# A change to a kernel

A Trainium2 kernel in raw Bass. Each change is traced through the code before it is run; then its result is given, and at the end why.

## The inputs

The reference program's inputs, by name, type and shape:

~~~text
x: float32 [8, 512, 512]
condB_theta: float32 [8]
condB_phi: float32 [8]
condB_t: float32 [8]
condB_safetyscore: float32 [8]
condB_gatescore: float32 [8]
L1_cond_W1: float32 [128, 512]
L1_cond_b1: float32 [512]
L1_cond_W2: float32 [512, 512]
L1_cond_b2: float32 [512]
L1_cond_Wsc: float32 [512, 512]
L1_cond_bsc: float32 [512]
L1_cond_Wsh: float32 [512, 512]
L1_cond_bsh: float32 [512]
L1_cond_gamma: float32 [512, 512]
L1_cond_beta: float32 [512, 512]
L1_cond_W_in: float32 [512, 512]
L1_cond_b_in: float32 [512]
L1_cond_W_out: float32 [512, 512]
L1_cond_b_out: float32 [512]
L2_cond_U: float32 [512, 32]
L2_cond_V: float32 [512, 32]
L2_cond_safety_bias: float32 [512]
L2_cond_gate_w1: float32 [128, 512]
L2_cond_gate_b1: float32 [128]
L2_cond_gate_w2: float32 [1, 128]
L2_cond_gate_b2: float32 [1]
L2_cond_resp_w: float32 [512, 32]
L2_cond_resp_b: float32 [512]
L3_cond_Wq: float32 [512, 512]
L3_cond_bq: float32 [512]
L3_cond_Wk: float32 [512, 512]
L3_cond_bk: float32 [512]
L3_cond_Wv: float32 [512, 512]
L3_cond_bv: float32 [512]
L3_cond_Wo: float32 [512, 512]
L3_cond_bo: float32 [512]
L3_cond_W1: float32 [512, 2048]
L3_cond_b1: float32 [2048]
L3_cond_W2: float32 [2048, 512]
L3_cond_b2: float32 [512]
L3_cond_gamma1: float32 [512]
L3_cond_beta1: float32 [512]
L3_cond_gamma2: float32 [512]
L3_cond_beta2: float32 [512]
~~~

## The kernel

This version passes the check below. Parts that the changes do not touch are left out, as marked.

~~~python
import itertools
from contextlib import ExitStack
import numpy as np
import concourse.bass as bass
import concourse.mybir as mybir
from concourse.alu_op_type import AluOpType as ALU
F32 = mybir.dt.float32
F32R = mybir.dt.float32r
ACT = mybir.ActivationFunctionType
P = 128
B, S, D = 8, 512, 512
J = D // P
# ... lines 13 to 16 left out
R = 32
FF = 2048
M = FF // P
PAIRS = B // 2
LN_EPS = 1e-5
GS_EPS = 1e-8
MASKED = -1e30
INV_SQRT_DH = float(1.0 / np.sqrt(DH))
TWO_PI = 2.0 * np.pi
TWO_PI_1 = 6.28125
TWO_PI_2 = float(np.float32(np.round((TWO_PI - TWO_PI_1) * 2.0**21) / 2.0**21))
TWO_PI_3 = float(TWO_PI - TWO_PI_1 - TWO_PI_2)
ROUND = 12582912.0
SIN_MAX = 3.1415925
SMALLS = [
    ("t", B), ("theta", B), ("phi", B), ("safety", B), ("gate", B), ("freq", 1),
    ("quarter", 5 * B), ("half_pi", 5 * B), ("t_b1", J), ("t_b2", J), ("b_sc", J), ("b_sh", J),
    ("b_in", J), ("b_out", J), ("gate_b1", 1), ("gate_w2", 1), ("gate_b2", 1), ("safety_bias", J),
    ("resp_b", J), ("bq", G), ("bk", G), ("bv", G), ("bo", J), ("b1", M), ("b2", J),
    ("gamma1", J), ("beta1", J), ("gamma2", J), ("beta2", J),
]
SMALL_AT, _n = {}, 0
for _name, _width in SMALLS:
    SMALL_AT[_name] = (_n, _width)
    _n += _width
N_SMALLS = _n
CT, ST_, NST, CP, SP_, NSP, SCALE, SHIFT = 0, 1, 2, 3, 4, 5, 6, 6 + J
N_PA = 6 + 2 * J
STRENGTH, GATE, GATE_1, GB2 = 0, 1, 2, 3
N_PB = 3 + J
def small(smalls, name, col=None):
    at, width = SMALL_AT[name]
    return smalls[:, at:at + width] if col is None else smalls[:, at + col:at + col + 1]
def aligned(address):
    return -(-address // 32) * 32
def sample_at(ap, b):
    return ap[bass.ds(b, 1), :, :, :].rearrange("b p j t -> (b p) j t")
def three_pass(pe, out, hi_lo_pairs, start=True, stop=True):
    n = len(hi_lo_pairs)
    for k, (w_hi, w_lo, x_hi, x_lo) in enumerate(hi_lo_pairs):
        pe.matmul(out, w_hi, x_hi, start=start and k == 0, stop=False)
        pe.matmul(out, w_hi, x_lo, start=False, stop=False)
        last = pe.matmul(out, w_lo, x_hi, start=False, stop=stop and k == n - 1)
    return last
def wait_apart(eng, sem, value, waited):
    eng.wait_ge(sem, value)
    eng.sem_inc(waited, 1)
SEQ = [(0, 0)] + [block for b in range(B) for block in ([(0, b + 1)] if b + 1 < B else []) + [(1, b)]]
AT = {block: n for n, block in enumerate(SEQ)}
XSLOTS, ZSLOTS, HSLOTS, PSLOTS = 4, 3, 3, 6
QKV_HI, QKV_LO = (0, 2, 5), (1, 3, 4)
MEAN_OF = 1.0 / (S * D)
STATS = ([[(1, 0, 0), (1, 1, 3)], [(2, 0, 0), (2, 1, 3), (3, 0, 5), (3, 1, 7)]]
         + [[(n + 2, 0, (0, 4)[n % 2]), (n + 2, 1, (3, 7)[n % 2])] for n in range(2, 2 * B - 3)]
         + [[], [(2 * B - 1, 0, 0), (2 * B - 1, 1, 3)], []])
def modulation_phase(nc, io, keep, psum):
    smalls, ident, pa = keep["smalls"], keep["ident"], keep["pa"]
    with ExitStack() as ctx:
        def sb(name, shape, dt=F32):
            return ctx.enter_context(nc.sbuf_tensor("a_" + name, shape, dt))
        def sem(name):
            return nc.alloc_semaphore("a_" + name)
        flat = lambda a: a.rearrange("p j s -> p (j s)")
        x = [keep["samples"][:, 0, :, :], keep["samples"][:, 1, :, :], keep["tokens"][:], keep["result"][:]]
        z = [sb(f"z{n}", [P, J, S])[:] for n in range(ZSLOTS)]
        z2 = z[2]
        third = sb("hl", [P, 2 * J, S], F32R)
        hi, lo = ([a[:, J * part:J * (part + 1), :] for a in (keep["normed"], keep["stack"][0], third)] for part in range(2))
        angle, turns, sines = sb("angle", [P, 5 * B]), sb("turns", [P, 5 * B]), sb("sines", [P, 5 * B])
        wt1 = keep["raw"][:, 5, 2, :].rearrange("p (j k) -> p j k", j=J)
        junk = flat(keep["raw"][:, 5, 0:2, :]).bitcast(mybir.dt.bfloat16)
        wt2, wsc, wsh = (keep["raw"][:, n, :, :].rearrange("p j (a k) -> p j a k", a=J) for n in range(3))
        h1, h2, pick = sb("h1", [P, J, DH]), sb("h2", [P, J, DH]), sb("pick", [P, B])
        spread_out = [z2[:, n, :] for n in range(3)]
        raw_in, raw_out = keep["raw"][:, 3, :, :], keep["raw"][:, 4, :, :]
        w_hi = [keep["w_in_hi"], keep["w_out_hi"]]
        w_lo = [keep["w_in_lo"], keep["w_out_lo"]]
        whole = lambda w: w[:].rearrange("p j a k -> p (j a k)") if not isinstance(w, bass.AP) else w.rearrange("p j a k -> p (j a k)")
        to_nmean, to_var = (keep["raw"][:, 5, 3, n * P:(n + 1) * P] for n in range(2))
        sums, ssq = sb("sums", [P, 2 * B, J]), sb("ssq", [P, 2 * B])
        nmean, var, inv = sb("nmean", [P, 2 * B]), sb("var", [P, 2 * B]), sb("inv", [P, 2 * B])
        eps = sb("eps", [P, 1])
# ... lines 99 to 105 stand in the diff
        x_ld, stored = ([sem(f"{n}{s}") for s in range(XSLOTS)] for n in ("x_ld", "stored"))
        ident_made, consts_made = sem("ident_made"), sem("consts_made")
        angles, mlp_act = sem("angles"), sem("mlp_act")
        t_full, h2_set, pa_made = sem("t_full"), sem("h2_set"), sem("pa_made")
        out_act, out_dve = sem("out_act"), sem("out_dve")
        w_hi_set, w_lo_set = sem("w_hi_set"), sem("w_lo_set")
        cross, rotated = sem("cross"), sem("rotated")
        mean_full, nmean_set, squared, var_full, inv_set = (sem(n) for n in ("mean_full", "nmean_set", "squared", "var_full", "inv_set"))
# ... lines 114 to 121 stand in the diff
        def freed(eng, u):
            st, b = SEQ[u // J]
            eng.wait_ge((biased, result)[st], J * b + u % J + 1)
        block = ctx.enter_context(nc.Block())
        @block.sync
        def _(sp):
            sp.dma_start(smalls[:], io["smalls"]).then_inc(small_ld, 16)
            sp.dma_start(gs_x[:], io["uv"]).then_inc(uv_ld, 16)
            sp.dma_start(wt1, io["t_w1"]).then_inc(tw_ld[0], 16)
            sp.dma_start(x[0], sample_at(io["x"], 0)).then_inc(x_ld[0], 16)
            sp.dma_start(wt2, io["t_w2"]).then_inc(tw_ld[1], 16)
            sp.dma_start(wsc, io["w_sc"]).then_inc(tw_ld[2], 16)
            sp.dma_start(wsh, io["w_sh"]).then_inc(tw_ld[3], 16)
            sp.dma_start(keep["gamma_t"][:], io["gamma_t"]).then_inc(gamma_ld, 16)
            sp.dma_start(keep["beta_t"][:], io["beta_t"]).then_inc(beta_ld, 16)
            sp.dma_start(raw_in, io["w_in"]).then_inc(win_ld, 16)
            sp.dma_start(x[1], sample_at(io["x"], 1)).then_inc(x_ld[1], 16)
            sp.dma_start(raw_out, io["w_out"]).then_inc(wout_ld, 16)
            for b in (2, 3):
                sp.dma_start(x[b], sample_at(io["x"], b)).then_inc(x_ld[b], 16)
            sp.wait_ge(t_full, 5)
            sp.wait_ge(w_lo_set, 2)
            for n, w in enumerate(("wq", "wk", "wv")):
                sp.dma_start(keep["raw"][:, QKV_LO[n], :, :], io[w]).then_inc(keep["w_ld"][n], 16)
            for b in range(B):
                s = b % XSLOTS
                sp.wait_ge(result, J * (b + 1))
                sp.dma_start(sample_at(io["x1"], b), x[s]).then_inc(stored[s], 16)
                if b + XSLOTS < B:
                    sp.wait_ge(stored[s], 16)
                    sp.dma_start(x[s], sample_at(io["x"], b + XSLOTS)).then_inc(x_ld[s], 16)
            for s in range(XSLOTS):
                sp.wait_ge(stored[s], 16 * (B // XSLOTS))
        @block.gpsimd
        def _(pool):
            pool.memset(to_nmean, -MEAN_OF).then_inc(consts_made, 1)
            pool.memset(to_var, MEAN_OF).then_inc(consts_made, 1)
            pool.memset(eps[:], LN_EPS / MEAN_OF / P).then_inc(consts_made, 1)
            pool.memset(h1[:], 0.0)
            pool.memset(h2[:], 0.0).then_inc(consts_made, 1)
# ... lines 162 to 168 stand in the diff
                pool.wait_ge(var_set, n + 1)
                pool.tensor_tensor(inv[:, n:n + 1], var[:, n:n + 1], keep["minus_half"][:, 0:1], ALU.pow).then_inc(inv_set, 1)
            pool.memset(ident[:], 0.0).then_inc(ident_made, 1)
            pool.memset(keep["minus_half"][:], -0.5).then_inc(consts_made, 1)
            pool.wait_ge(consts_made, 5)
            pool.wait_ge(ident_made, 1)
            pool.affine_select(out=ident[:], in_=ident[:], compare_op=ALU.not_equal, fill=1.0, base=0,
                               pattern=[[-1, P]], channel_multiplier=1).then_inc(ident_made, 1)
            pool.wait_ge(ident_made, 2)
            pool.tensor_tensor(pick[:], ident[:, 0:B], ident[:, DH:DH + B], ALU.add).then_inc(ident_made, 1)
            for j in (2, 3):
                pool.wait_ge(ident_made, j + 1)
                pool.tensor_tensor(pick[:], pick[:], ident[:, j * DH:j * DH + B], ALU.add).then_inc(ident_made, 1)
            pool.wait_ge(ident_made, 5)
            pool.tensor_tensor(gs_t, ident[0:2 * R, 0:R], ident[0:2 * R, R:2 * R], ALU.add).then_inc(gs_t_made, 1)
            pool.wait_ge(gs_t_made, 2)
# ... lines 185 to 194 stand in the diff
                    gs_lengths()
                    deviation(first)
                gs_lengths(3 if k else 1)
                if second is not None:
                    deviation(second)
                gs_lengths(1 if k else 0)
        @block.vector
        def _(dve):
            done, left = [0], iter(range(R))
            def chain(ins):
                done[0] += 1
                ins.then_inc(angles, 1)
                dve.wait_ge(angles, done[0])
            def gs_first():
# ... lines 209 to 236 stand in the diff
                c = (CT, CP)[half]
                dve.wait_ge(x_ld[s], 16 * (b // XSLOTS + 1))
                dve.wait_ge(cross, J * b + 2 * half + 2)
                xs = flat(x[s][:, 2 * half:2 * half + 2, :])
                dve.scalar_tensor_tensor(xs, xs, pa[:, b, c:c + 1], flat(z[n % ZSLOTS][:, 2 * half:2 * half + 2, :]),
                                         ALU.mult, ALU.add, accum_out=sums[:, n, half:half + 1]).then_inc(rotated, 1)
            def mean(n):
                width = (2, J)[SEQ[n][0]]
                dve.wait_ge(mean_full, n + 1)
                dve.tensor_reduce(nmean[:, n:n + 1], stat_bank[:, 0:width], mybir.AxisListType.X, ALU.add).then_inc(nmean_set, 1)
            def centre(n):
                st, b = SEQ[n]
                src = z[n % ZSLOTS] if st else x[b % XSLOTS]
                dve.wait_ge(nmean_set, n + 1)
                if st:
                    dve.wait_ge(squared, n + 1)
                else:
                    dve.wait_ge(rotated, 2 * b + 2)
                for half in range(2):
                    at = slice(2 * half, 2 * half + 2)
                    dve.scalar_tensor_tensor(flat(z[n % ZSLOTS][:, at, :]), flat(src[:, at, :]), nmean[:, n:n + 1],
                                             flat(keep["gamma_t"][:, at, :]), ALU.add, ALU.mult).then_inc(centred, 1)
            def spread(n):
                dve.wait_ge(var_full, n + 1)
                dve.tensor_copy(var[:, n:n + 1], stat_bank[:, J:J + 1]).then_inc(var_set, 1)
            def shift(n, *halves):
                dve.wait_ge(inv_set, n + 1)
                for half in halves or (0, 1):
                    zs = flat(z[n % ZSLOTS][:, 2 * half:2 * half + 2, :])
                    dve.wait_ge(centred, 2 * n + half + 1)
                    dve.scalar_tensor_tensor(zs, zs, inv[:, n:n + 1], flat(keep["beta_t"][:, 2 * half:2 * half + 2, :]),
                                             ALU.mult, ALU.add).then_inc(shifted, 1)
            def low(n, *halves):
                for half in halves or (0, 1):
                    at = slice(2 * half, 2 * half + 2)
                    dve.wait_ge(hi_set, J * n + 2 * half + 2)
                    dve.tensor_tensor(flat(lo[n % HSLOTS][:, at, :]), flat(z[n % ZSLOTS][:, at, :]),
                                      flat(hi[n % HSLOTS][:, at, :]).bitcast(F32), ALU.subtract).then_inc(lo_set, 1)
            def finish(b, jo):
                dve.wait_ge(product, J * AT[1, b] + jo + 1)
                xs = x[b % XSLOTS][:, jo, :]
                dve.scalar_tensor_tensor(xs, bank(J * AT[1, b] + jo), small(smalls, "b_out", jo), xs, ALU.add, ALU.add,
                                         accum_out=keep["pooled"][:, b, jo:jo + 1]).then_inc(result, 1)
            def weight_split(k, raw):
                dve.tensor_copy(whole(w_hi[k]), raw).then_inc(w_hi_set, 1)
                weight_low(k, whole(w_lo[k]), raw, whole(w_hi[k]))
            def weight_low(k, out, raw, high):
                dve.wait_ge(w_hi_set, k + 1)
                dve.tensor_tensor(out, raw, high.bitcast(F32), ALU.subtract).then_inc(w_lo_set, 1)
            dve.wait_ge(small_ld, 16)
            dve.tensor_scalar(angle[:, 0:B], small(smalls, "t"), 5000.0, small(smalls, "freq"), ALU.mult, ALU.mult)
            dve.tensor_copy(angle[:, B:2 * B], small(smalls, "theta"))
            dve.tensor_copy(angle[:, 2 * B:3 * B], small(smalls, "theta"))
            dve.tensor_copy(angle[:, 3 * B:4 * B], small(smalls, "phi"))
            chain(dve.tensor_copy(angle[:, 4 * B:5 * B], small(smalls, "phi")))
            chain(dve.scalar_tensor_tensor(turns[:], angle[:], 1.0 / TWO_PI, small(smalls, "quarter"), ALU.mult, ALU.add))
            chain(dve.tensor_scalar(turns[:], turns[:], ROUND, None, ALU.add))
            chain(dve.tensor_scalar(turns[:], turns[:], -ROUND, None, ALU.add))
            for step in (TWO_PI_1, TWO_PI_2, TWO_PI_3):
                chain(dve.scalar_tensor_tensor(angle[:], turns[:], -step, angle[:], ALU.mult, ALU.add))
            chain(dve.tensor_tensor(angle[:], angle[:], small(smalls, "half_pi"), ALU.add))
            chain(dve.tensor_scalar(angle[:], angle[:], SIN_MAX, -SIN_MAX, ALU.min, ALU.max))
            dve.wait_ge(mlp_act, 1)
            sine = lambda k: sines[:, k * B:(k + 1) * B]
            dve.tensor_copy(pa[:, :, ST_], sine(1))
            dve.tensor_scalar(pa[:, :, NST], sine(1), -1.0, None, ALU.mult)
            dve.tensor_copy(pa[:, :, CT], sine(2))
            dve.tensor_copy(pa[:, :, SP_], sine(3))
            dve.tensor_scalar(pa[:, :, NSP], sine(3), -1.0, None, ALU.mult)
            dve.tensor_copy(pa[:, :, CP], sine(4)).then_inc(angles, 1)
            dve.wait_ge(angles, 10)
            rotate(0, 0)
            dve.wait_ge(t_full, 3)
            dve.wait_ge(consts_made, 4)
            dve.tensor_tensor(h2[:, :, 0:B], t_bank(0)[:, 0:J * B].rearrange("p (j b) -> p j b", j=J),
                              small(smalls, "t_b2").unsqueeze(2).to_broadcast([P, J, B]), ALU.add).then_inc(h2_set, 1)
            rotate(0, 1)
            mean(0)
            dve.wait_ge(t_full, 4)
            dve.tensor_copy(spread_out[2], t_bank(3)).then_inc(out_dve, 1)
            dve.wait_ge(gamma_ld, 16)
            centre(0)
            spread(0)
            dve.wait_ge(t_full, 5)
            for k, col, b_name in ((0, SCALE, "b_sc"), (1, SHIFT, "b_sh")):
                dve.tensor_tensor(pa[:, :, col:col + J].rearrange("p b j -> p j b"),
                                  t_bank(k)[:, 0:J * B].rearrange("p (j b) -> p j b", j=J),
                                  small(smalls, b_name).unsqueeze(2).to_broadcast([P, J, B]), ALU.add).then_inc(pa_made, 1)
            dve.wait_ge(beta_ld, 16)
            shift(0)
            dve.wait_ge(win_ld, 16)
            weight_split(0, flat(raw_in))
            low(0)
            rotate(1, 0)
            rotate(1, 1)
            mean(1)
            centre(1)
            spread(1)
            shift(1)
            dve.wait_ge(wout_ld, 16)
            weight_split(1, flat(raw_out))
            low(1)
            gs_first()
            for k in range(B + 1):
                first, second = AT.get((1, k)), AT.get((0, k + 2))
                prev = AT.get((0, k + 1)) if k else None
                if prev is not None:
                    shift(prev, 0)
                if first is not None:
                    mean(first)
                if prev is not None:
                    shift(prev, 1)
                if first is not None:
                    gs_step()
                    centre(first)
                    spread(first)
                if k:
                    finish(k - 1, 0)
# ... lines 355 to 363 stand in the diff
                    low(prev, 1)
                if first is not None:
                    shift(first, 1)
                if k:
                    finish(k - 1, 1)
                    gs_step()
                if k == B - 1:
                    low(first)
                if k:
                    finish(k - 1, 2)
                if k and second is not None:
                    rotate(k + 2, 0)
                    rotate(k + 2, 1)
                if k:
                    finish(k - 1, 3)
                    gs_step()
                if first is not None and second is not None or k == B - 2:
                    low(first, 0)
                if second is not None:
                    mean(second)
                    centre(second)
                if first is not None and second is not None or k == B - 2:
                    low(first, 1)
                if second is not None:
                    spread(second)
                if k:
                    gs_step()
        @block.scalar
        def _(act):
            def crosses(b, half):
                n, s = AT[0, b], b % XSLOTS
                act.wait_ge(x_ld[s], 16 * (b // XSLOTS + 1))
                if n >= ZSLOTS:
                    act.wait_ge(lo_set, 2 * (n - ZSLOTS + 1))
                for j, c in ((0, ST_), (1, NST)) if half == 0 else ((2, SP_), (3, NSP)):
                    act.activation(z[n % ZSLOTS][:, j, :], x[s][:, j ^ 1, :], ACT.Copy, scale=pa[:, b, c:c + 1]).then_inc(cross, 1)
            def squares(n):
                st, b = SEQ[n]
                act.wait_ge(nmean_set, n + 1)
                if st == 0:
                    act.wait_ge(rotated, 2 * b + 2)
                else:
                    act.wait_ge(biased, J * (b + 1))
                act.activation(junk, flat(z[n % ZSLOTS] if st else x[b % XSLOTS]), ACT.Square, bias=nmean[:, n:n + 1],
                               accum_out=ssq[:, n:n + 1]).then_inc(squared, 1)
            def silu_high(n, j):
                b, zs = SEQ[n][1], z[n % ZSLOTS][:, j, :]
                act.wait_ge(shifted, 2 * n + j // 2 + 1)
                act.activation(zs, zs, ACT.Silu, bias=pa[:, b, SHIFT + j:SHIFT + j + 1],
                               scale=pa[:, b, SCALE + j:SCALE + j + 1]).then_inc(silu, 1)
                act.wait_ge(silu, J * n + j + 1)
                if j == 0 and n >= HSLOTS:
                    act.wait_ge(product, J * (n - HSLOTS + 1))
                act.activation(hi[n % HSLOTS][:, j, :], zs, ACT.Copy).then_inc(hi_set, 1)
            def bias(b, jo):
                n = AT[1, b]
                act.wait_ge(product, J * AT[0, b] + jo + 1)
                if jo == 0 and n >= ZSLOTS:
                    act.wait_ge(lo_set, 2 * (n - ZSLOTS + 1))
                act.activation(z[n % ZSLOTS][:, jo, :], bank(J * AT[0, b] + jo), ACT.Identity, bias=small(smalls, "b_in", jo),
                               accum_out=sums[:, n, jo:jo + 1]).then_inc(biased, 1)
            act.wait_ge(angles, 9)
            act.activation(sines[:], angle[:], ACT.Sin).then_inc(mlp_act, 1)
            act.wait_ge(t_full, 1)
            act.wait_ge(consts_made, 4)
            for j in range(J):
                ins = act.activation(h1[:, j, 0:B], t_bank(0)[:, j * B:(j + 1) * B], ACT.Silu, bias=small(smalls, "t_b1", j))
            ins.then_inc(mlp_act, 1)
            act.wait_ge(angles, 10)
            crosses(0, 0)
            act.wait_ge(t_full, 2)
            act.activation(spread_out[0], t_bank(1), ACT.Copy).then_inc(out_act, 1)
            crosses(0, 1)
            act.wait_ge(t_full, 4)
            act.activation(spread_out[1], t_bank(2), ACT.Copy).then_inc(out_act, 1)
            squares(0)
            act.wait_ge(pa_made, 2)
            for j in range(J):
                silu_high(0, j)
            crosses(1, 0)
# ... lines 444 to 481 left out
        def _(pe):
            def mean(n):
# ... lines 484 to 490 left out
                width = (2, J)[st]
                pe.matmul(stat_bank[:, 0:width], to_nmean, sums[:, n, 0:width], start=True, stop=True).then_inc(mean_full, 1)
# ... lines 493 to 496 left out
            def gs_products():
# ... lines 498 to 502 left out
                last.then_inc(gs_full, 1)
# ... lines 504 to 565 left out
KEYS_AT = {0: 0, 1: S, 3: 2 * S - P, 2: 2 * S}
# ... lines 567 to 614 left out
def attention_phase(nc, io, keep, psum):
    smalls, ident, pb, pooled = keep["smalls"], keep["ident"], keep["pb"], keep["pooled"]
    with ExitStack() as ctx:
        def sb(name, shape, dt=F32):
            return ctx.enter_context(nc.sbuf_tensor("b_" + name, shape, dt))
        def sem(name):
            return ctx.enter_context(nc.semaphore("b_" + name))
# ... lines 622 to 693 left out
        def turn_out(eng, m, k, taken):
# ... lines 695 to 698 left out
            at, width = KEYS_AT[tiles[0]], S // len(heads)
            out = turned[:, heads[0]:heads[-1] + 1, at:at + width]
# ... lines 701 to 705 left out
        def _(sp):
# ... lines 707 to 714 left out
            def stack_rows(n):
# ... lines 716 to 718 left out
                for h in range(HG):
                    for row, (a, step) in enumerate(((1, 1), (0, 2), (1, 2))):
                        sp.dma_start(stack[n % 2][row * DH:(row + 1) * DH, 2 * h:2 * h + 2, :].bitcast(F32),
# ... lines 722 to 769 left out
        def _(pool):
# ... lines 771 to 774 left out
            for n in range(3):
                pool.wait_ge(qkv_hi_set, n + 1)
                pool.tensor_tensor(qkv_lo[n], qkv_raw[n], qkv_hi[n].bitcast(F32), ALU.subtract).then_inc(qkv_lo_set, 1)
            def prepare_rstd(b):
                pool.wait_ge(mv_set, T * (b + 1))
                pool.tensor_scalar(var[:], mv[:, :, 1], LN_EPS, None, ALU.add).then_inc(var_set, 1)
                pool.wait_ge(var_set, b + 1)
                pool.tensor_tensor(rstd[:], var[:], keep["minus_half"][:], ALU.pow).then_inc(rstd_set, 1)
            def spread_recs(n):
# ... lines 784 to 786 left out
                pool.tensor_copy(rec_rows, recs[:].rearrange("p h t -> p t h").unsqueeze(3).to_broadcast([P, T, HG, DH])).then_inc(rec_spread, 1)
            def split(b, j):
# ... lines 789 to 794 left out
                pool.tensor_tensor(by_tile(xl[:, j, :]), scaled(b, j), by_tile(xh[:, j, :].bitcast(F32)), ALU.subtract).then_inc(xl_set, 1)
# ... lines 796 to 810 left out
        def _(dve):
# ... lines 812 to 814 left out
            dve.tensor_tensor(coefs, keep["gs_state"][:, 1, :], keep["gs_inv"][:], ALU.mult).then_inc(u_set, 1)
# ... lines 816 to 818 left out
            dve.tensor_scalar(gate_w2, ident[:], 0.0, small(smalls, "gate_w2"), ALU.mult, ALU.add).then_inc(gate_dve, 1)
            dve.wait_ge(row_ld, 16 * 6)
            dve.tensor_tensor(row_f, row_f, row_add, ALU.add).then_inc(row_made, 1)
# ... lines 822 to 826 left out
            dve.tensor_tensor(row_lo, row_f, row_hi, ALU.subtract).then_inc(row_made, 1)
            dve.wait_ge(row_made, 3)
            dve.tensor_scalar(row_lo, row_lo, ident[3 * R:3 * R + 2, 3 * R + 1:3 * R + 2], None, ALU.mult).then_inc(row_made, 1)
# ... lines 830 to 835 left out
            dve.scalar_tensor_tensor(steer[3 * R:3 * R + 2, :, :].rearrange("r j k -> r (j k)"), row_hi,
                                     ident[3 * R:3 * R + 2, 3 * R:3 * R + 1], row_lo, ALU.mult, ALU.add).then_inc(row_made, 1)
# ... lines 838 to 843 left out
            dve.tensor_tensor(strength[:], strength[:], mod[:], ALU.mult).then_inc(gate_dve, 1)
# ... lines 845 to 850 left out
            dve.tensor_tensor(flat_steer[2 * R:3 * R, :], psum[2 * R:3 * R, 6, :], flat_steer[2 * R:3 * R, :].bitcast(F32),
                              ALU.subtract).then_inc(steer_dve, 1)
            dve.wait_ge(gate_dve, 3)
            def result_constants():
                for j in range(J):
                    dve.tensor_scalar(pb[:, :, GB2 + j], small(smalls, "gate"), small(smalls, "b2", j), None, ALU.mult)
                dve.tensor_copy(pb[:, :, GATE], small(smalls, "gate"))
                dve.tensor_scalar(pb[:, :, GATE_1], small(smalls, "gate"), -1.0, None, ALU.add)
            def max_unit(n, u):
# ... lines 860 to 866 left out
                for t in tiles:
                    width = P * (t + 1)
                    got = sc(n, u)[:, at:at + width]
                    last = dve.tensor_tensor_reduce(got, got, mask[:, S - width:S], -INV_SQRT_DH, -2.0 * MASKED, ALU.add, ALU.min,
                                                    mx[n % 2][:, h, t:t + 1])
                    at += width
                last.then_inc(s_dve, 1)
            def qk_low(b, g, m):
                name = ("qk"[m], b, g)
                dve.wait_ge(qk_hi, 2 * (G * b + g) + m + 1)
                dve.scalar_tensor_tensor(qk[:, 3 * m, :].bitcast(F32R), pj(name), bias[m][:, g:g + 1], qk[:, 1 + m, :],
                                         ALU.add, ALU.subtract).then_inc(pj_dve, 1)
            def p_low(b):
                dve.wait_ge(p_hi, b + 1)
                dve.tensor_tensor(psb[R:2 * R, :], pj(("p", b, 0))[R:2 * R, :], psb[R:2 * R, :].bitcast(F32),
                                  ALU.subtract).then_inc(pj_dve, 1)
            def steered(b, j):
                wait_full(dve, ("st", b, j))
                dve.scalar_tensor_tensor(x[:, j, :], pj(("st", b, j)), pb[:, b, STRENGTH:STRENGTH + 1], x[:, j, :], ALU.mult,
                                         ALU.add).then_inc(pj_dve, 1)
# ... lines 887 to 891 left out
            def normalise(b, t):
                if t == 0:
                    dve.wait_ge(rstd_set, b + 1)
                dve.tensor_scalar(tokens_of(b)[:, t, :], tokens_of(b)[:, t, :], mv[:, t, 0:1], rstd[:, t:t + 1], ALU.subtract,
                                  ALU.mult).then_inc(normed, 1)
# ... lines 897 to 901 left out
            def over_sums(n):
# ... lines 903 to 905 left out
                dve.tensor_tensor(ctx_at(n), ctx_at(n), pj(name), ALU.mult).then_inc(pj_dve, 1)
            def ctx_low(n):
                dve.wait_ge(ch_set, n + 1)
                dve.scalar_tensor_tensor(low_at(n), ctx_at(n), bias[2][:, n % G:n % G + 1], ch[:, n % G, :].bitcast(F32), ALU.add,
                                         ALU.subtract).then_inc(cl_set, 1)
# ... lines 911 to 913 left out
            def wo_low(j):
                dve.wait_ge(w_hi_set, j + 1)
                dve.tensor_tensor(w_lo["wo"][:, j, :], wo_raw[:, j, :], w_hi["wo"][:, j, :].bitcast(F32), ALU.subtract).then_inc(w_lo_set, 1)
            def w1_low(n):
                dve.wait_ge(w_hi_set, J + n + 1)
                dve.tensor_tensor(w1_lo[n], w1_raw[n], w1_hi[n].bitcast(F32), ALU.subtract).then_inc(w_lo_set, 1)
            def beside(n, u):
# ... lines 921 to 948 left out
                if n == GROUPS - 1:
                    if u < J:
                        if u == 0:
                            dve.wait_ge(sample_ld, 32)
                        dve.tensor_tensor(qk[:, u, :], qk[:, u, :], tok[:, u, :], ALU.add).then_inc(mid_set, 1)
# ... lines 954 to 969 left out
        def _(act):
# ... lines 971 to 980 left out
            def exponentials(n, u):
# ... lines 982 to 988 left out
                for t in tiles:
                    width = P * (t + 1)
                    act.activation(rows[:, h, ROWS_AT[t]:ROWS_AT[t] + width], sc(n, u)[:, at:at + width], ACT.Exp,
                                   bias=mx[n % 2][:, h, t:t + 1], scale=-1.0, accum_out=sums[n % 2][:, h, t:t + 1]).then_inc(e_act, 1)
                    at += width
# ... lines 994 to 1107 left out
        def _(pe):
# ... lines 1109 to 1144 left out
            def qk_piece(b, g, part):
                m, j = part // J, part % J
                name, w, at = ("qk"[m], b, g), ("wq", "wk")[m], slice(g * P, (g + 1) * P)
# ... lines 1148 to 1155 left out
            def v_piece(b, t, j):
                name, at = ("v", b, t), slice(t * P, (t + 1) * P)
# ... lines 1158 to 1164 left out
            def wo_piece(b, part):
                jo, g = part // G, part % G
                name, at = ("wo", b, jo), slice(jo * P, (jo + 1) * P)
# ... lines 1168 to 1176 left out
            def score(n, u):
# ... lines 1178 to 1184 left out
                for t in tiles:
                    width = P * (t + 1)
                    last = pe.matmul(sc(n, u)[:, at:at + width], stack[n % 2][0:3 * DH, 2 * h, t * P:(t + 1) * P],
                                     stack[n % 2][0:3 * DH, 2 * h + 1, 0:width], start=True, stop=True)
                    at += width
# ... lines 1190 to 1224 left out
            def beside(n, u):
# ... lines 1226 to 1231 left out
                if g == 0:
# ... lines 1233 to 1235 left out
                    if u >= 6 and b and present(b):
                        for part in (2 * (u - 6), 2 * (u - 6) + 1):
                            v_piece(b, V_LATER[part // J], part % J)
# ... lines 1239 to 1310 left out
def feed_forward_phase(nc, io, keep, psum):
    smalls, ident, pb = keep["smalls"], keep["ident"], keep["pb"]
    MID_AT, TIN_AT, BACK_AT = 4, 5, 10
    with ExitStack() as ctx:
        def sb(name, shape, dt=F32):
            return ctx.enter_context(nc.sbuf_tensor("c_" + name, shape, dt))
        def sem(name):
            return ctx.enter_context(nc.semaphore("c_" + name))
# ... lines 1319 to 1328 left out
        h_hi, h_lo = ([a[:, J * part:J * (part + 1), :] for a in normed] for part in range(2))
# ... lines 1330 to 1386 left out
        def _(pool):
            def norm(b):
                wait_apart(pool, mv_set, T * (b + 1), waited["pool"])
                pool.tensor_scalar(var[:], mv[:, :, 1], LN_EPS, None, ALU.add).then_inc(var_set, 1)
                wait_apart(pool, var_set, b + 1, waited["pool"])
                pool.tensor_tensor(rstd[:], var[:], keep["minus_half"][:], ALU.pow).then_inc(rstd_set, 1)
            def sample(i, s, ahead):
# ... lines 1394 to 1396 left out
                for j in range(J):
                    wait_apart(pool, gated, J * b + J + j + 1, waited["pool"])
                    pool.tensor_scalar(base[:, j, :], base[:, j, :], cur[s][:, GB2 + j:GB2 + j + 1], None,
                                       ALU.add).then_inc(out_set, 1)
# ... lines 1401 to 1410 left out
        def _(dve):
            def weight_low(n):
                dve.wait_ge(w_hi_set, n - J + 1)
                dve.tensor_tensor(w_lo[n], w_raw[n], w_hi[n].bitcast(F32), ALU.subtract).then_inc(w_lo_set, 1)
# ... lines 1415 to 1417 left out
            def add_attention(b, j):
# ... lines 1419 to 1421 left out
                dve.tensor_tensor(x[:, j, :], x[:, j, :], d[:, j, :], ALU.add).then_inc(mid_set, 1)
            def start_result(s, b, j):
# ... lines 1424 to 1427 left out
                dve.scalar_tensor_tensor(base[:, j, :], d[:, j, :], cur[s][:, GATE_1:GATE_1 + 1], x[:, j, :], ALU.mult,
                                         ALU.add).then_inc(base_set, 1)
# ... lines 1430 to 1434 left out
            def normalise(b):
                dve.wait_ge(rstd_set, b + 1)
                for t in range(T):
                    dve.tensor_scalar(tok[:, t, :], tok[:, t, :], mv[:, t, 0:1], rstd[:, t:t + 1], ALU.subtract,
                                      ALU.mult).then_inc(normed, 1)
            def norm_low(s, b, j):
                dve.wait_ge(h_hi_set, J * b + j + 1)
                dve.tensor_tensor(by_tile(h_lo[s][:, j, :]), scaled(j), by_tile(h_hi[s][:, j, :].bitcast(F32)),
                                  ALU.subtract).then_inc(h_lo_set, 1)
            def split(b, m):
# ... lines 1445 to 1449 left out
                dve.tensor_tensor(act_lo[k][:], act_f[:], act_hi[k][:].bitcast(F32), ALU.subtract).then_inc(act_lo_set, 1)
            def sample(i, s, ahead):
# ... lines 1452 to 1474 left out
                for j in range(J):
                    dve.scalar_tensor_tensor(base[:, j, :], total(j), cur[s][:, GATE:GATE + 1], base[:, j, :], ALU.mult,
                                             ALU.add).then_inc(gated, 1)
# ... lines 1478 to 1533 left out
        def _(pe):
# ... lines 1535 to 1551 left out
            def first_product(s, b, m):
                n, at = M * b + m, slice(m * P, (m + 1) * P)
# ... lines 1554 to 1632 left out
def build(nc, io):
    with ExitStack() as ctx:
        def sb(name, shape, dt=F32):
            return ctx.enter_context(nc.sbuf_tensor("k_" + name, shape, dt))
# ... lines 1637 to 1640 left out
        keep = {
# ... lines 1642 to 1646 left out
            "d_st": [ctx.enter_context(nc.semaphore(f"d_st{n}")) for n in range(2)],
            "sample_ld": ctx.enter_context(nc.semaphore("sample_ld")),
            "w_ld": [ctx.enter_context(nc.semaphore(f"w_ld{n}")) for n in range(6)],
        }
        with ExitStack() as middle:
            for n, shape in (("pa", [P, B, N_PA]), ("pooled", [P, B, J]),
                             ("gs_x", [P, 2, R, J]), ("gs_state", [2 * R, 2, R]), ("gs_gram", [2 * R, R]), ("gs_inv", [2 * R, R])):
                keep[n] = middle.enter_context(nc.sbuf_tensor("k_" + n, shape, F32))
            with ExitStack() as first:
                for k, part in enumerate(("hi", "lo")):
                    keep[f"w_in_{part}"] = keep["stack"][1][:, J * k:J * (k + 1), :].rearrange("p j (a k) -> p j a k", a=J)
                    keep[f"w_out_{part}"] = first.enter_context(nc.sbuf_tensor(f"k_w_out_{part}", [P, J, J, P], F32R))
# ... lines 1659 to 1677 left out
~~~

## The check

Each version is built for the chip and then run in the instruction-level simulator with its race detector on. The run must end, and the outputs must be finite and agree with the reference within bounds. A version can fail by a data race, a semaphore race, a deadlock, NaN or inf, wrong values, a read of memory that it has not written, or a refusal by the build. The simulator fills memory that was never written with NaN and refuses most reads of bytes that still belong to an earlier tile.

## Change 1, to the kernel above

~~~diff
--- before.py
+++ after.py
@@ -99,7 +99,8 @@
         gs_x, gs_gram, gs_inv = keep["gs_x"], keep["gs_gram"], keep["gs_inv"]
         gs_a, gs_t = keep["gs_state"][:, 0, :], keep["gs_state"][:, 1, :]
         gs_half, root, norm = sb("gs_half", [2 * R, 1]), sb("gs_root", [2 * R, 1]), sb("gs_norm", [2 * R, 1])
-        row, square, excess, cut_a, cut_t = sb("gs_row", [2 * R, R]), *(sb("gs_" + n, [2 * R, 1]) for n in ("square", "excess", "cut_a", "cut_t"))
+        row, square = ([sb(f"gs_{n}{k}", [2 * R, width]) for k in range(2)] for n, width in (("row", R), ("square", 1)))
+        excess, cut_a, cut_t = (sb("gs_" + n, [2 * R, 1]) for n in ("excess", "cut_a", "cut_t"))
         small_ld, uv_ld = sem("small_ld"), sem("uv_ld")
         tw_ld = [sem(f"tw_ld{n}") for n in range(4)]
         win_ld, wout_ld, gamma_ld, beta_ld = sem("win_ld"), sem("wout_ld"), sem("gamma_ld"), sem("beta_ld")
@@ -114,8 +115,8 @@
         centred, shifted, silu, hi_set = sem("centred"), sem("shifted"), sem("silu"), sem("hi_set")
         lo_set, var_set = sem("lo_set"), sem("var_set")
         product, biased, result = sem("product"), sem("biased"), sem("result")
-        gs_full, gs_set, gs_row, gs_root, gs_norms, gs_chain, gs_t_made = (
-            sem("gs_" + n) for n in ("full", "set", "row", "root", "norms", "chain", "t_made"))
+        gs_full, gs_set, gs_row, gs_root, gs_norms, gs_chain, gs_t_made, gs_cut, gs_cut_out = (
+            sem("gs_" + n) for n in ("full", "set", "row", "root", "norms", "chain", "t_made", "cut", "cut_out"))
         bank = lambda u: psum[:, u % PSLOTS, :]
         stat_bank, gs_bank = psum[:, 6, :], psum[:, 7, :]
         t_bank = lambda k: psum[:, 2 + k, :]
@@ -162,7 +163,9 @@
             pool.memset(gs_half[:], 0.5).then_inc(gs_t_made, 1)
             def gs_length(i):
                 pool.wait_ge(gs_row, i + 1)
-                pool.tensor_tensor(root[:], row[:, i:i + 1], gs_half[:], ALU.pow).then_inc(gs_root, 1)
+                if i:
+                    pool.wait_ge(gs_chain, 4 * i - 3)
+                pool.tensor_tensor(root[:], row[i % 2][:, i:i + 1], gs_half[:], ALU.pow).then_inc(gs_root, 1)
                 pool.wait_ge(gs_root, i + 1)
                 pool.tensor_scalar(norm[:], root[:], GS_EPS, None, ALU.add).then_inc(gs_norms, 1)
             def deviation(n):
@@ -185,10 +188,16 @@
             left = iter(range(R))
             def gs_lengths(count=1):
                 for i in itertools.islice(left, count):
-                    gs_length(i)
+                    if i + 1 < R:
+                        pool.wait_ge(gs_chain, 4 * i + 2)
+                        pool.tensor_scalar(cut_t[:], gs_t[:, i:i + 1], square[i % 2][:], -1.0, ALU.mult, ALU.mult).then_inc(gs_cut, 1)
+                        pool.wait_ge(gs_cut, i + 1)
+                        pool.scalar_tensor_tensor(gs_t[:, i + 1:R], row[i % 2][:, i + 1:R], cut_t[:], gs_t[:, i + 1:R], ALU.mult,
+                                                  ALU.add).then_inc(gs_cut_out, 1)
+                        gs_length(i + 1)
             deviation(0)
             deviation(1)
-            gs_lengths()
+            gs_length(0)
             for k in range(B + 1):
                 first, second = AT.get((1, k)), AT.get((0, k + 2))
                 if first is not None:
@@ -209,28 +218,26 @@
                 dve.wait_ge(gs_full, 1)
                 dve.tensor_copy(gs_gram[:], gs_bank[0:2 * R, 0:R])
                 dve.tensor_copy(gs_a, gs_bank[0:2 * R, 0:R]).then_inc(gs_set, 1)
-                dve.wait_ge(gs_t_made, 2)
                 gs_row_of(0)
             def gs_row_of(i):
-                dve.wait_ge(gs_set, 2 * i + 1)
-                dve.transpose(row[:], gs_a[:, i:i + 1].to_broadcast([2 * R, R])).then_inc(gs_row, 1)
+                dve.wait_ge(gs_set, i + 1)
+                if i > 1:
+                    dve.wait_ge(gs_cut_out, i - 1)
+                dve.transpose(row[i % 2][:], gs_a[:, i:i + 1].to_broadcast([2 * R, R])).then_inc(gs_row, 1)
             def gs_step():
                 for i in itertools.islice(left, 1):
-                    seen = 5 * i
+                    r, sq, behind = row[i % 2], square[i % 2], slice(i + 1, R)
                     dve.wait_ge(gs_norms, i + 1)
                     dve.reciprocal(gs_inv[:, i:i + 1], norm[:]).then_inc(gs_chain, 1)
                     if i + 1 < R:
-                        dve.wait_ge(gs_chain, seen + 1)
-                        dve.tensor_tensor(square[:], gs_inv[:, i:i + 1], gs_inv[:, i:i + 1], ALU.mult).then_inc(gs_chain, 1)
-                        dve.wait_ge(gs_chain, seen + 2)
-                        dve.tensor_scalar(excess[:], row[:, i:i + 1], square[:], 2.0, ALU.mult, ALU.subtract).then_inc(gs_chain, 1)
-                        dve.tensor_scalar(cut_t[:], gs_t[:, i:i + 1], square[:], -1.0, ALU.mult, ALU.mult).then_inc(gs_chain, 1)
-                        dve.wait_ge(gs_chain, seen + 3)
-                        dve.tensor_scalar(cut_a[:], gs_a[:, i:i + 1], excess[:], square[:], ALU.mult, ALU.mult).then_inc(gs_chain, 1)
-                        dve.wait_ge(gs_chain, seen + 5)
-                        behind = slice(i + 1, R)
-                        for part, cut in ((gs_a, cut_a), (gs_t, cut_t)):
-                            dve.scalar_tensor_tensor(part[:, behind], row[:, behind], cut[:], part[:, behind], ALU.mult, ALU.add).then_inc(gs_set, 1)
+                        dve.wait_ge(gs_chain, 4 * i + 1)
+                        dve.tensor_tensor(sq[:], gs_inv[:, i:i + 1], gs_inv[:, i:i + 1], ALU.mult).then_inc(gs_chain, 1)
+                        dve.wait_ge(gs_chain, 4 * i + 2)
+                        dve.tensor_scalar(excess[:], r[:, i:i + 1], sq[:], 2.0, ALU.mult, ALU.subtract).then_inc(gs_chain, 1)
+                        dve.wait_ge(gs_chain, 4 * i + 3)
+                        dve.tensor_scalar(cut_a[:], gs_a[:, i:i + 1], excess[:], sq[:], ALU.mult, ALU.mult).then_inc(gs_chain, 1)
+                        dve.wait_ge(gs_chain, 4 * i + 4)
+                        dve.scalar_tensor_tensor(gs_a[:, behind], r[:, behind], cut_a[:], gs_a[:, behind], ALU.mult, ALU.add).then_inc(gs_set, 1)
                         gs_row_of(i + 1)
             def rotate(b, half):
                 n, s = AT[0, b], b % XSLOTS
@@ -355,9 +362,10 @@
                 else:
                     rotate(2, 0)
                     rotate(2, 1)
-                gs_step()
+                    gs_step()
                 if prev is not None:
                     low(prev, 0)
+                    gs_step()
                 if first is not None:
                     shift(first, 0)
                 if prev is not None:
~~~

### Trace

1. The diff, in order.
 - Allocation: `row` and `square` become two-slot lists ([64,32] and [64,1]); `excess`, `cut_a` and `cut_t` stay single.
 - Semaphores: `gs_cut` and `gs_cut_out` are new.
 - Pool `gs_length`: gains a wait on `gs_chain` at 4i-3 and reads `row[i % 2]`.
 - Pool `gs_lengths`: computes `cut_t`, updates `gs_t`, then calls `gs_length(i + 1)`. The opening call becomes `gs_length(0)`.
 - DVE: the wait on `gs_t_made` goes; `gs_row_of` waits `gs_set` i+1 and `gs_cut_out` i-1; `gs_step` has four chain increments and updates `gs_a` only.
 - DVE loop: one `gs_step()` moves into the `else`, and one goes under `if prev is not None`.

2. Names and space. The comprehension gives tensors gs_row0, gs_row1, gs_square0 and gs_square1, all distinct. Growth is 128 bytes for the row and one small slot for the square per partition. Two semaphores are added to a set whose full count is not printed; the Trainium skill's overview gives 256 per core. The printed lines show nothing near that.

3. Counts on `gs_chain`. Step i gives reciprocal 4i+1, square 4i+2, excess 4i+3, cut_a 4i+4. Step 0: 1 to 4; step 15: 61 to 64; step 31 only the reciprocal, 125. The waits 4i+1 to 4i+4 match. Pool waits 4i+2 for the square, and 4i-3 = 4(i-1)+1 for the reciprocal that read the single `norm`. Only DVE increments it, in order.

4. Counts on `gs_set`. The copy gives 1 and the `gs_a` update of step i gives i+2. `gs_row_of(i)` waits i+1, which is the update of step i-1; `gs_row_of(31)` waits 32, from step 30. No printed line elsewhere waits on it.

5. Can transpose i overwrite a `row` slot that is still read? Slot i%2 was last row i-2. Pool reads it in the `gs_t` update of item i-2, which brings `gs_cut_out` to i-1, the value waited for. For i=1 the slot is fresh; for i=2 the wait is 1; for i=31 it is 30, from item 29. Pool's `root` read of row i-2 precedes `norm` i-2, whose increment DVE already met. DVE's own readers at step i-2 are behind `gs_set` i+1. The slot is free.

6. Can `square[i % 2]` be overwritten early? DVE reaches it at step i after `gs_norms` i+1. That increment follows Pool's item i-1 and so `cut_t` of item i-2, for which Pool waited on `gs_cut`. DVE's readers of square i-2 are behind chain waits. Closed by `dve.wait_ge(gs_norms, i + 1)`.

7. Does Pool read `gs_t[:, i+1]` before its own update i has landed? No Pool wait names `gs_cut_out`. Item i issues the `gs_t` update, root i+1, norm i+1. Item i+1 waits for chain 4i+6, which DVE raises only after `gs_norms` i+2, that is, after norm i+1 completed. The Trainium skill's GPSIMD page says that each core takes its share of an instruction after finishing its share of the one before, and that cores drift only from each other. Norm i+1 complete on all cores thus means update i finished on all of them; the partitions 0-63 are the same too. The single `cut_t`, read by update i and rewritten by item i+1, has the same cover.

8. `root` and `norm`. Root i+1 overwrites what norm i read: `gs_row` i+2 comes from DVE after it met `gs_norms` i+1. Norm i+1 overwrites what reciprocal i read: chain 4i+1 is waited for. Both hold.

9. The initial `gs_t`. Pool makes it and waits `gs_t_made` 2 before the first item, so DVE, which no longer touches it in this phase, loses nothing. The attention phase reads `gs_state[:, 1, :]` on DVE. Last update is item 30, before norm 31, which DVE awaits at step 31, so DVE has it ordered.

10. DVE operands. `excess` reads row i after Pool's norm i, itself behind `gs_row` i+1. `cut_a` reads `gs_a[:, i]` written by step i-1, behind `gs_set` i+1. `cut_a` is rewritten only after its reader's `gs_set`, and `excess` only after its reader's chain count. The inputs all start at partition 0. All are written.

11. Values. The old step used row i, square i and column i of `gs_t`, untouched since step i-1, with factor -1. Pool now does the same product and sum on columns i+1 to 31, still with row i. Row i+1 depends on `gs_a` alone. The arithmetic is kept.

12. Can Pool and DVE lock? Item i needs step i whole, since `gs_length(i + 1)` needs transpose i+1. Step i needs item i-1 (norm i and `gs_cut_out`).
 - k=0 on DVE: step 0, spread(2), step 1, shift(2), spread(3). Pool: item 0, deviation(2), item 1, deviation(3). Step 1 needs item 0, which step 0 frees; shift(2) needs deviation(2), which comes before item 1. No cycle.
 - k=1 on DVE: shift(3), step 2, spread(4), step 3, shift(4), step 4, step 5, spread(5), step 6. Pool: item 2, deviation(4), items 3 to 5, deviation(5), item 6. Step 3 needs item 2; shift(4) needs deviation(4), behind item 2 only; step 6 needs item 5, which precedes deviation(5).
 - The moved `gs_step` matters here: it now stands after low(prev, 0), still between spread(first) and shift(first), five steps against five items.
 - k=6: steps 27 to 31 against items 27 to 30 and an empty 31. `second` is None for both.
 - k=7: `prev` is None, so a call is lost, but 2 + 6·5 = 32 steps are already spent. Step 31 is reached and `gs_inv[:, 31]` written.

13. Before the loop, DVE finishes spread(1) and shift(1), then `gs_first`. Pool has deviation(0), deviation(1), then `gs_length(0)`, waiting `gs_row` 1. That order runs. The PE lines that feed `mean_full` and `product` are partly left out; Pool's new waits name only `gs_chain`, raised by DVE, and `gs_cut`, raised by Pool itself.

14. Legality. Pool `tensor_scalar` with a [P,1] pointer and an immediate has SBUF operands only. Pool `scalar_tensor_tensor` is a form the printed Pool code did not use before; the operands are fp32 SBUF with a pointer scalar. The Trainium skill bars Pool from PSUM but does not say whether this form is refused.

15. Weighing: counts, slots and the interleaving all close. The riskiest access is transpose i into `row[i % 2]` while Pool's `gs_t` update may still read it, closed by `dve.wait_ge(gs_cut_out, i - 1)`. What doubt remains is the Pool form of step 14. The forecast is a pass.

Verdict before the run: it passes the check (chance of passing: 84 in 100).

### Result

The version was refused by the build.

~~~text
ValueError: I-135: Engine Pool is invalid for TensorScalarPtr instruction. Must be DVE. A scalar_tensor_tensor runs only on the Vector engine (DVE), and the compiler refuses the program. Use nc.vector.scalar_tensor_tensor
  line 1669, in build: modulation_phase(nc, io, keep, psum)
  line 156, in modulation_phase: @block.gpsimd
  line 204, in _: gs_lengths()
  line 195, in gs_lengths: pool.scalar_tensor_tensor(gs_t[:, i + 1:R], row[i % 2][:, i + 1:R], cut_t[:], gs_t[:, i + 1:R], ALU.mult,
~~~

## Trying a fix

Step 14 flagged it: line 195's `pool.scalar_tensor_tensor`, added in `gs_lengths`, is refused because Pool takes no TensorScalarPtr of that form. The same product and sum need two Pool instructions, a counted wait between them, and a scratch: `gs_inv[:, i + 1:R]` has the exact width and is as yet unused.

~~~diff
--- before.py
+++ after.py
@@ -192,7 +192,8 @@
                         pool.wait_ge(gs_chain, 4 * i + 2)
                         pool.tensor_scalar(cut_t[:], gs_t[:, i:i + 1], square[i % 2][:], -1.0, ALU.mult, ALU.mult).then_inc(gs_cut, 1)
-                        pool.wait_ge(gs_cut, i + 1)
-                        pool.scalar_tensor_tensor(gs_t[:, i + 1:R], row[i % 2][:, i + 1:R], cut_t[:], gs_t[:, i + 1:R], ALU.mult,
-                                                  ALU.add).then_inc(gs_cut_out, 1)
+                        pool.wait_ge(gs_cut, 2 * i + 1)
+                        pool.tensor_scalar(gs_inv[:, i + 1:R], row[i % 2][:, i + 1:R], cut_t[:], None, ALU.mult).then_inc(gs_cut, 1)
+                        pool.wait_ge(gs_cut, 2 * i + 2)
+                        pool.tensor_tensor(gs_t[:, i + 1:R], gs_inv[:, i + 1:R], gs_t[:, i + 1:R], ALU.add).then_inc(gs_cut_out, 1)
                         gs_length(i + 1)
             deviation(0)
~~~

Both replacement forms are already used on Pool. `gs_cut` now reaches 2i+1 and 2i+2, as waited for, and `gs_cut_out` still rises once per item. The new risk is the scratch: reciprocal i+1 overwrites column i+1 of `gs_inv` only after `gs_norms` i+2, behind the sum, while step i reads column i alone. No space is added. A race that the refusal hid, around the `gs_t` update of step 7, remains the main doubt. Chance of passing: 85 in 100.

The patched version passed the check.

The run confirms that the build accepts both Pool instructions and that the checker accepts the scratch; the patched version was not run on a chip. The patch cures the fault and keeps the `gs_t` update on Pool, at the price of one more Pool instruction and wait per item. That `gs_inv` was "as yet unused" holds in the printed lines for the columns behind item i; for the left-out lines it was assumed.

## Why change 1 failed

The rule comes from the build's message and concerns the instruction together with its engine: a `scalar_tensor_tensor` runs only on the Vector engine. Operand placement, dtype, schedule and semaphore values play no part, and item 0 is enough to meet it. Before the change the update was legal because it ran as `dve.scalar_tensor_tensor(part[:, behind], ...)`.

On a chip. The build refuses this version, so no program exists and nothing reaches a chip.

The trace in hindsight. Step 14 reached the right instruction and noted that printed Pool code had never used the form, but settled nothing. Step 15 left it as residual doubt and forecast a pass. SBUF placement, fp32 and a pointer scalar speak for the operands, not for the engine.

The printed code gave a strong sign, though not the rule itself. Every printed `scalar_tensor_tensor` outside the change is issued by `dve`, while Pool uses `tensor_scalar` (with a pointer too, as in `cur[s][:, GB2 + j:GB2 + j + 1]`), `tensor_tensor`, `memset`, `tensor_copy` and `affine_select`. The Vector engine page of the Trainium skill treats `scalar_tensor_tensor` among Vector instructions.

Step 7 found no Pool wait on `gs_cut_out` and rested the order on `gs_norms` and `gs_chain`. The patched version adds no such wait and passed, so the checker accepts that order. The same chain orders the next item's rewrites of `cut_t` and of the scratch. The semaphore values of steps 3 and 4 and the 32 steps hold.

To carry over. When a change moves an instruction from the Vector engine to Pool, check that Pool accepts that very instruction, apart from its operands: by this message `scalar_tensor_tensor` runs only on the Vector engine, while the patched version runs `tensor_scalar` with a pointer and `tensor_tensor` on Pool.
